# Rewriting the routed-expert phase as a software pipeline over experts, with new waits and PSUM banks on all five engines

A Trainium2 kernel in raw Bass, reviewed for correctness before it was run.

## The reference

~~~python
import numpy as np
import jax
import jax.numpy as jnp
def _softmax(x, axis=-1):
    return jax.nn.softmax(x, axis=axis)
def _gelu(x):
    return jax.nn.gelu(x, approximate=True)
def _silu(x):
    return jax.nn.silu(x)
def _sigmoid(x):
    return jax.nn.sigmoid(x)
def _layernorm(x, axis=-1, eps=1e-05):
    m = jnp.mean(x, axis=axis, keepdims=True)
    v = jnp.var(x, axis=axis, keepdims=True)
    return (x - m) / jnp.sqrt(v + eps)
def _scatter_add(tgt, idx, src, axis=0):
    return tgt.at[idx].add(src)
def _segment_sum(src, seg, n):
    return jax.ops.segment_sum(src, seg, n)
kernel_name = 'mk_adaln_d1_jaxref_r4_4acef3'
def setup_inputs(seed: int=0):
    np.random.seed(seed)
    _w = jnp.asarray
    def _L0_attn_setup():
        import jax, jax.numpy as jnp
        import numpy as np
        import math
        D_MODEL = 512
        NUM_HEADS = 16
        HEAD_DIM = D_MODEL // NUM_HEADS
        key = jax.random.key(seed)
        k_x, k_wqkv, k_bqkv, k_wo, k_bo = jax.random.split(key, 5)
        B, S = (2, 512)
        scale = 1.0 / math.sqrt(D_MODEL)
        return {'x': jax.random.normal(k_x, (B, S, D_MODEL), dtype=jnp.float32), 'w_qkv': jax.random.normal(k_wqkv, (3 * D_MODEL, D_MODEL), dtype=jnp.float32) * scale, 'b_qkv': jax.random.normal(k_bqkv, (3 * D_MODEL,), dtype=jnp.float32) * 0.01, 'w_out': jax.random.normal(k_wo, (D_MODEL, D_MODEL), dtype=jnp.float32) * scale, 'b_out': jax.random.normal(k_bo, (D_MODEL,), dtype=jnp.float32) * 0.01}
    _L0_attn_in = _L0_attn_setup()
    def _L0_ffn_setup():
        import jax, jax.numpy as jnp
        import numpy as np
        H = 512
        F = 352
        E = 64
        TOP_K = 6
        CAP = 128
        SCALE = 1.0
        F_SH = 2 * F
        B, S = (1, 512)
        key = jax.random.key(seed)
        ks = jax.random.split(key, 8)
        s = 0.02
        return {'hidden_states': jax.random.normal(ks[0], (B, S, H), jnp.float32), 'gate_w': jax.random.normal(ks[1], (E, H), jnp.float32) * s, 'w_gate': jax.random.normal(ks[2], (E, H, F), jnp.float32) * s, 'w_up': jax.random.normal(ks[3], (E, H, F), jnp.float32) * s, 'w_down': jax.random.normal(ks[4], (E, F, H), jnp.float32) * s, 'sh_gate': jax.random.normal(ks[5], (F_SH, H), jnp.float32) * s, 'sh_up': jax.random.normal(ks[6], (F_SH, H), jnp.float32) * s, 'sh_down': jax.random.normal(ks[7], (H, F_SH), jnp.float32) * s}
    _L0_ffn_in = _L0_ffn_setup()
    _L0_c = _w((lambda *s: np.random.randn(*s).astype(np.float32) * 0.05)(2, 512))
    _L0_wmod = _w((lambda *s: np.random.randn(*s).astype(np.float32) * 0.05)(512, 6 * 512) * 512 ** (-0.5))
    _d = {'L0_attn_x': _L0_attn_in['x'], 'L0_attn_w_qkv': _L0_attn_in['w_qkv'], 'L0_attn_b_qkv': _L0_attn_in['b_qkv'], 'L0_attn_w_out': _L0_attn_in['w_out'], 'L0_attn_b_out': _L0_attn_in['b_out'], 'L0_ffn_gate_w': _L0_ffn_in['gate_w'], 'L0_ffn_w_gate': _L0_ffn_in['w_gate'], 'L0_ffn_w_up': _L0_ffn_in['w_up'], 'L0_ffn_w_down': _L0_ffn_in['w_down'], 'L0_ffn_sh_gate': _L0_ffn_in['sh_gate'], 'L0_ffn_sh_up': _L0_ffn_in['sh_up'], 'L0_ffn_sh_down': _L0_ffn_in['sh_down'], 'L0_c': _L0_c, 'L0_wmod': _L0_wmod}
    _x0 = _d['L0_attn_x']
    _d['L0_attn_x'] = jax.random.normal(jax.random.fold_in(jax.random.key(seed), 1), (2, 1024, 512), dtype=_x0.dtype)
    del _x0
    return _d
def reference(L0_attn_x, L0_attn_w_qkv, L0_attn_b_qkv, L0_attn_w_out, L0_attn_b_out, L0_ffn_gate_w, L0_ffn_w_gate, L0_ffn_w_up, L0_ffn_w_down, L0_ffn_sh_gate, L0_ffn_sh_up, L0_ffn_sh_down, L0_c, L0_wmod):
    def _L0_attn_ref(x, w_qkv, b_qkv, w_out, b_out):
        import jax, jax.numpy as jnp
        import numpy as np
        import math
        D_MODEL = 512
        NUM_HEADS = 16
        HEAD_DIM = D_MODEL // NUM_HEADS
        B, S, D = x.shape
        H, Hd = (NUM_HEADS, HEAD_DIM)
        qkv = jnp.einsum('bsd,ed->bse', x, w_qkv) + b_qkv
        qkv = qkv.reshape(B, S, 3, H, Hd)
        q = jnp.transpose(qkv[:, :, 0], (0, 2, 1, 3))
        k = jnp.transpose(qkv[:, :, 1], (0, 2, 1, 3))
        v = jnp.transpose(qkv[:, :, 2], (0, 2, 1, 3))
        scores = jnp.einsum('bhqd,bhkd->bhqk', q, k) / math.sqrt(Hd)
        causal = jnp.triu(jnp.full((S, S), -jnp.inf, dtype=scores.dtype), k=1)
        scores = scores + causal[None, None]
        attn = jax.nn.softmax(scores, axis=-1)
        out = jnp.einsum('bhqk,bhkd->bhqd', attn, v)
        out = jnp.transpose(out, (0, 2, 1, 3)).reshape(B, S, D)
        return jnp.einsum('bsd,ed->bse', out, w_out) + b_out
    def _L0_ffn_ref(hidden_states, gate_w, w_gate, w_up, w_down, sh_gate, sh_up, sh_down):
        import jax, jax.numpy as jnp
        import numpy as np
        H = 512
        F = 352
        E = 64
        TOP_K = 6
        CAP = 128
        SCALE = 1.0
        F_SH = 2 * F
        B, S = (1, 512)
        b, s, _ = hidden_states.shape
        x = hidden_states.reshape(-1, H)
        T = x.shape[0]
        logits = x.astype(jnp.float32) @ gate_w.astype(jnp.float32).T
        scores = jax.nn.softmax(logits, axis=-1)
        topk_w, topk_idx = jax.lax.top_k(scores, TOP_K)
        topk_w = topk_w * SCALE
        eid = topk_idx.reshape(-1)
        x_exp = jnp.repeat(x, TOP_K, axis=0)
        order = jnp.argsort(eid)
        eid_s = eid[order]
        counts = jnp.bincount(eid, length=E)
        starts = jnp.cumsum(counts) - counts
        pos = jnp.arange(T * TOP_K) - starts[eid_s]
        valid = pos < CAP
        pos_c = jnp.where(valid, pos, CAP)
        buf = jnp.zeros((E, CAP + 1, H), x.dtype).at[eid_s, pos_c].set(x_exp[order])
        g = jax.nn.silu(jnp.einsum('ech,ehf->ecf', buf, w_gate))
        u = jnp.einsum('ech,ehf->ecf', buf, w_up)
        d = jnp.einsum('ecf,efh->ech', g * u, w_down)
        out_s = jnp.where(valid[:, None], d[eid_s, pos_c], 0.0)
        out_exp = jnp.zeros_like(out_s).at[order].set(out_s)
        y = jnp.einsum('tkh,tk->th', out_exp.reshape(T, TOP_K, H), topk_w)
        y = y.astype(x.dtype).reshape(b, s, H)
        gs = jax.nn.silu(hidden_states @ sh_gate.T)
        us = hidden_states @ sh_up.T
        y = y + gs * us @ sh_down.T
        return y
    x = L0_attn_x
    mod = (_silu(L0_c) @ L0_wmod).reshape(L0_c.shape[0], 6, 1, -1)
    sa, ca, ga, sb, cb, gb = (mod[:, 0], mod[:, 1], mod[:, 2], mod[:, 3], mod[:, 4], mod[:, 5])
    ga = (2 * (ga >= 0) - 1) * jnp.maximum(jnp.abs(ga), 0.25)
    gb = (2 * (gb >= 0) - 1) * jnp.maximum(jnp.abs(gb), 0.25)
    h = _layernorm(x, axis=-1) * (1 + ca) + sa
    x = x + ga * _L0_attn_ref(h, L0_attn_w_qkv, L0_attn_b_qkv, L0_attn_w_out, L0_attn_b_out)
    h = _layernorm(x, axis=-1) * (1 + cb) + sb
    x = x + gb * _L0_ffn_ref(h, L0_ffn_gate_w, L0_ffn_w_gate, L0_ffn_w_up, L0_ffn_w_down, L0_ffn_sh_gate, L0_ffn_sh_up, L0_ffn_sh_down)
    return x
_drawn_inputs = setup_inputs
def setup_inputs(seed=0):
    import zlib
    import numpy as np
    out = dict(_drawn_inputs(seed))
    spreads = {}
    factors = {'L0_attn_b_qkv': 8.0,
     'L0_attn_b_out': 8.0,
     'L0_ffn_gate_w': 8.0,
     'L0_ffn_w_gate': 8.0,
     'L0_ffn_w_up': 8.0,
     'L0_ffn_w_down': 8.0,
     'L0_ffn_sh_gate': 4.014,
     'L0_ffn_sh_up': 3.924,
     'L0_ffn_sh_down': 3.919}
    for name, (base, spread) in spreads.items():
        noise = np.random.default_rng([zlib.crc32(name.encode()), seed]).standard_normal(out[name].shape)
        drawn = base * np.exp(spread * noise) if base else spread * noise
        out[name] = jnp.asarray(drawn.astype(out[name].dtype))
    for name, factor in factors.items():
        out[name] = (out[name] * factor).astype(out[name].dtype)
    return out
~~~

## The kernel before

This version passed the check below.

Parts that the change does not touch are left out, as marked.

~~~python
from contextlib import ExitStack
import concourse.bass as bass
from concourse import mybir
P = 128
F32 = mybir.dt.float32
BF16 = mybir.dt.bfloat16
U32 = mybir.dt.uint32
ACT = mybir.ActivationFunctionType
ALU = mybir.AluOpType
AX_X = mybir.AxisListType.X
B, S, D = 2, 1024, 512
T = B * S
KD = D // P
NT = T // P
TB = S // P
H, HD = 16, 32
HG = P // HD
NG = H // HG
GT = 4
GN = GT * P
E, F, TOPK, CAP = 64, 352, 6, 128
FC = -(-F // P)
FR = F - (FC - 1) * P
FS = 2 * F
SC = -(-FS // P)
SR = FS - (SC - 1) * P
TD = T + P
EPS = 1e-5
SCALE = float(HD) ** -0.5
MASKED = 1e30
DROPPED = float(1 << 20)
SA, CA, GA, SB, CB, GB = range(6)
START, DSTART = 1, 16
UNROLL = 4
def build(nc, x, wqkv, bqkv, wo, bo, gatew, wgu, wd, shgu, shd, c, wmod, out):
    x_rows = x.rearrange("(t p) d -> p t d", p=P)
    out_rows = out.rearrange("(t p) d -> p t d", p=P)
    h2_dram = nc.dram_tensor("h2_dram", [TD, D], F32, kind="Internal").ap()
    y_dram = nc.dram_tensor("y_dram", [TD, D], F32, kind="Internal").ap()
    slot_dram = nc.dram_tensor("slot_dram", [CAP * E, 2], F32, kind="Internal").ap()
# ... lines 41 to 43 left out
    with ctx:
        def sb(name, shape, dt=F32):
            return ctx.enter_context(nc.sbuf_tensor(name, shape, dt))
        def sem(name):
            return ctx.enter_context(nc.semaphore(name))
        def wait_alone(eng, what, value):
            eng.wait_ge(what, value)
            eng.nop(nofuse=True)
        psum = ctx.enter_context(nc.psum_tensor("psum", [P, 8, 512], F32))
# ... lines 53 to 68 left out
        used = [0]
        def carve(shape, dt=F32, at=None):
            n = 1
            for s in shape[1:]:
# ... lines 73 to 120 left out
        ROW_SRC = (CB, SB, GB)
        with nc.Block() as block:
# ... lines 123 to 144 left out
            @block.gpsimd
            def _(pool):
                nc.gpsimd.iota(iota_e[:, :], [[1, E]], base=0, channel_multiplier=0,
                               allow_small_or_imprecise_dtypes=True).then_inc(const_g, 1)
                nc.gpsimd.iota(tok_id[:, :], [[P, GT]], base=0, channel_multiplier=1,
                               allow_small_or_imprecise_dtypes=True).then_inc(const_g, 1)
                nc.gpsimd.iota(empty[:, :, 0], [[0, E]], base=T, channel_multiplier=1,
                               allow_small_or_imprecise_dtypes=True).then_inc(const_g, 1)
                pool.wait_ge(const_v, 5)
                nc.gpsimd.affine_select(out=ident[:, :], in_=ident[:, :], compare_op=ALU.not_equal, fill=1.0,
                                        base=0, pattern=[[-1, P]], channel_multiplier=1).then_inc(const_g, 1)
# ... lines 156 to 160 left out
                nc.gpsimd.affine_select(out=before_bf[:, :], in_=ones_bf[:, :], compare_op=ALU.is_gt, fill=0.0,
                                        base=0, pattern=[[1, P]], channel_multiplier=-1).then_inc(const_g, 1)
                pool.dma_start(h2_rows[:, NT, :], zeros).then_inc(scattered, 16)
                pool.dma_start(y_rows[:, NT, :], zeros).then_inc(added, 16)
                pool.wait_ge(scattered, 16)
                pool.wait_ge(added, 16)
            @block.tensor
            def _(pe):
# ... lines 169 to 199 left out
            def _(act):
                act.sem_inc(h_out, START)
                act.wait_ge(small_in, 48)
                nc.scalar.activation(cs, cT, ACT.Silu).then_inc(c_silu, 1)
                with act.Fori(0, B) as b:
                    act.wait_ge(ln_var, b + 1)
                    nc.scalar.activation(std, var, ACT.Sqrt).then_inc(ln_std, 1)
                    act.wait_ge(mod_fix, 5)
                    for n in range(2):
                        act.wait_ge(h_mm, START + b * 2 + n + 1)
                        for k in range(KD):
                            nc.scalar.activation(hT[:, k, bass.ds(b * S + n * GN, GN)], psum[:, n * KD + k, :],
                                                 ACT.Identity, bias=modT[:, SA, k, bass.ds(b, 1)],
                                                 scale=modT[:, CA, k, bass.ds(b, 1)]).then_inc(h_out, 1)
            @block.vector
            def _(dve):
                nc.vector.memset(ident[:, :], 0.0).then_inc(const_v, 1)
                nc.vector.memset(ident_bf[:, :], 0.0).then_inc(const_v, 1)
                nc.vector.memset(mask_bf[:, :], 0.0).then_inc(const_v, 1)
# ... lines 219 to 232 left out
                for w in (GA, GB):
                    nc.vector.tensor_scalar(clamp, modT[:, w, :, :], -0.25, None, ALU.min).then_inc(mod_fix, 1)
                    nc.vector.tensor_scalar(cT, modT[:, w, :, :], 0.0, None, ALU.is_ge).then_inc(mod_fix, 1)
                    nc.vector.tensor_scalar(modT[:, w, :, :], modT[:, w, :, :], 0.25, None, ALU.max)\
                        .then_inc(mod_fix, 1)
# ... lines 238 to 242 left out
                    dve.wait_ge(mod_fix, fixed)
                    nc.vector.tensor_tensor(modT[:, w, :, :], modT[:, w, :, :], cT, ALU.mult).then_inc(mod_fix, 1)
                    fixed += 1
                    dve.wait_ge(mod_fix, fixed)
# ... lines 247 to 251 left out
                for n in range(3 * B):
                    r, b = divmod(n, B)
                    for k in range(KD):
# ... lines 255 to 257 left out
                        nc.vector.tensor_scalar(diag[m % 2], ident[:, :], modT[:, ROW_SRC[r], k, b:b + 1], None,
                                                ALU.mult).then_inc(diag_ready, 1)
                for n in range(3 * B):
                    dve.wait_ge(row_mm, (n + 1) * KD)
                    nc.vector.tensor_copy(rowsB[:, n // B, n % B, :], psum[:, 1 + n, :]).then_inc(row_out, 1)
                with dve.Fori(0, B) as b:
# ... lines 264 to 269 left out
                    dve.wait_ge(ln_v, b * 17 + 16)
                    nc.vector.tensor_scalar(var, mv[:, :, 1], EPS, None, ALU.add).then_inc(ln_var, 1)
                    dve.wait_ge(ln_std, b + 1)
                    nc.vector.reciprocal(rstd, std).then_inc(ln_v, 1)
                    dve.wait_ge(ln_v, b * 17 + 17)
                    for t in range(TB):
# ... lines 276 to 278 left out
                        nc.vector.tensor_scalar(xn[:, n, t % GT, :], xs[:, b * TB + t, :], mv[:, t, 0:1],
                                                rstd[:, t:t + 1], ALU.subtract, ALU.mult).then_inc(xn_ready, 1)
        used[0] = 0
        wg = carve([P, KD * 3, P])
# ... lines 283 to 305 left out
        BANKS = (4, 5)
        O_BANKS = (6, 7)
        units = [(i, h) for i in range(TB) for h in range(HG)]
        NU = len(units)
        uses = [("q", 0), ("q", 1), ("k", 0), ("k", 1), ("v", 0), ("v", 1), ("vt", 0), ("vt", 1)]
        QKV_USES = len(uses)
# ... lines 312 to 317 left out
        PER = len(uses) // 2
        assert len(uses) % 2 == 0
        def s_bank(n):
            return psum[:, 2 * (n % 2):2 * (n % 2) + 2, :].rearrange("p a b -> p (a b)")
        def empty_bank(eng, mine, it, m):
            if m % 2 != mine:
                return
            what = uses[m]
            eng.wait_ge(t_ready[mine], it * PER + m // 2 + 1)
            src = psum[:, BANKS[mine], :]
            if what[0] in "qkv" and len(what[0]) == 1:
# ... lines 329 to 336 left out
            else:
                if what[0] == "vt":
                    dst = v[:, what[1] * 4:what[1] * 4 + 4, :].rearrange("p a b -> p (a b)")
                else:
                    _, i, h, j0 = what
                    w = (min(i + 1, j0 + 4) - j0) * P
                    if h == 0 and j0 == 0 and i >= 2 or (i >= 2 and m % 2 == mine):
                        eng.wait_ge(pv_done, it * TB + i - 1)
                    dst = pT[:, i % 2, h, j0 * P:j0 * P + w]
                    src = psum[:, BANKS[mine], 0:w]
# ... lines 347 to 349 left out
        with nc.Block() as block:
# ... lines 351 to 464 left out
            def _(dve):
                dve.sem_inc(t_free[1], START)
                dve.sem_inc(o_done, START)
                nc.vector.tensor_scalar(bqs, bq[:, 0, :], -SCALE, None, ALU.mult).then_inc(bqs_ready, 1)
                dve.wait_ge(bqs_ready, 1)
                def lows(it, n):
# ... lines 471 to 476 left out
                def combine(it, i, b, g):
# ... lines 478 to 482 left out
                    nc.vector.tensor_tensor(oT[:, g, bass.ds(b * S + i * P, P)], psum[:, bank, 0:P],
                                            rden_T[:, i % 2, :], ALU.mult).then_inc(o_done, 1)
                with dve.Fori(0, B) as b:
                    with dve.Fori(0, NG) as g:
# ... lines 487 to 587 left out
        NGRP = T // GN
        HB = S // GN
        with nc.Block() as block:
            @block.sync
            def _(sp):
# ... lines 593 to 599 left out
                with sp.Fori(0, NGRP) as it:
                    sp.wait_ge(h2_ready, it * GT + GT)
                    sp.dma_start(h2_rows[:, bass.ds(it * GT, GT), :], h2).then_inc(h2_out, 16)
                sp.wait_ge(h2_out, DSTART + 16 * NGRP)
            @block.gpsimd
            def _(pool):
                with pool.Fori(0, NGRP) as it:
                    wait_alone(pool, dest_ready, it + 1)
                    for t in range(GT):
                        for k in range(TOPK):
                            pool.indirect_dma_start(
                                out=slot_dram, out_offset=bass.IndirectOffsetOnAxis(ap=dest_u[:, t, k:k + 1], axis=0),
                                in_=entry[:, t, k, :], in_offset=None, bounds_check=CAP * E - 1,
                                oob_is_err=False).then_inc(scattered, 16)
                pool.wait_ge(scattered, DSTART + NGRP * GT * TOPK * 16)
            @block.tensor
            def _(pe):
                pe.wait_ge(w3_in, 80)
                with pe.Fori(0, NGRP) as it:
# ... lines 619 to 645 left out
                    def gate_up(f):
                        if f >= 2:
                            pe.wait_ge(gu_done, it * SC + f - 1)
                        for half in range(2 if f < SC - 1 else 1):
                            for k in range(KD):
                                last = nc.tensor.matmul(psum[:, (f % 2) * 2 + half, :],
                                                        sgu[:, k * (2 * SC - 1) + 2 * f + half, :], h2T[:, k, :],
                                                        start=(k == 0), stop=(k == KD - 1))
                        last.then_inc(gu_mm, 1)
# ... lines 655 to 657 left out
                    for t in range(GT):
                        nc.tensor.matmul(psum[:, 5, t * E:(t + 1) * E], before_bf[:, :], picked[:, t, :],
                                         start=True, stop=False)
                        for u in range(t):
                            nc.tensor.matmul(psum[:, 5, t * E:(t + 1) * E], ones_bf[:, :], picked[:, u, :],
                                             start=False, stop=False)
                        last = nc.tensor.matmul(psum[:, 5, t * E:(t + 1) * E], ones_bf[:, :], carry_bf[:, :],
                                                start=False, stop=True)
                    last.then_inc(pos_mm, 1)
                    for f in range(2, SC):
                        gate_up(f)
                    pe.wait_ge(gu_done, it * SC + SC)
                    for t in range(GT):
                        if t >= 2:
                            pe.wait_ge(sd_done, START + it * GT + t - 1)
                        for f in range(SC):
                            rows = P if f < SC - 1 else SR
                            last = nc.tensor.matmul(psum[:, 6 + t % 2, :], guS[0:rows, f, t * P:(t + 1) * P],
                                                    sd[0:rows, f, :], start=(f == 0), stop=(f == SC - 1))
                        last.then_inc(sd_mm, 1)
            @block.scalar
            def _(act):
                act.wait_ge(bg_ready, 1)
                with act.Fori(0, B) as b:
                    with act.Fori(0, HB) as m:
                        it = b * HB + m
                        act.wait_ge(h2_out, DSTART + it * 16)
                        for j in (0, 2):
                            act.wait_ge(y_mm, it * KD + j + 1)
                            nc.scalar.activation(yT[:, j, :], psum[:, j, :], ACT.Identity,
                                                 bias=boga[:, j, bass.ds(b, 1)],
                                                 scale=modT[:, GA, j, bass.ds(b, 1)]).then_inc(y_act, 1)
                        act.wait_ge(l2_var, it + 1)
                        nc.scalar.activation(std3, var3, ACT.Sqrt).then_inc(l2_std, 1)
# ... lines 692 to 696 left out
                        for f in range(SC):
                            act.wait_ge(gu_mm, it * SC + f + 1)
                            if f >= 2:
                                act.wait_ge(gu_done, it * SC + f - 1)
                            rows = P if f < SC - 1 else SR
                            nc.scalar.activation(silu[0:rows, f % 2, :], psum[0:rows, (f % 2) * 2, :], ACT.Silu)\
                                .then_inc(gu_silu, 1)
            @block.vector
            def _(dve):
                dve.sem_inc(sd_done, START)
                for b in range(B):
                    i_ = nc.vector.tensor_tensor(boga[:, :, b], boT[:, :], modT[:, GA, :, b], ALU.mult)
                nc.vector.memset(carry[:, :], 0.0)
                nc.vector.memset(carry_bf[:, :], 0.0).then_inc(bg_ready, 1)
                dve.wait_ge(bg_ready, 1)
                with dve.Fori(0, B) as b:
                    with dve.Fori(0, HB) as m:
                        it = b * HB + m
                        dve.wait_ge(h2_out, DSTART + it * 16)
                        for j in (1, 3):
                            dve.wait_ge(y_mm, it * KD + j + 1)
                            nc.vector.tensor_scalar(yT[:, j, :], psum[:, j, :], modT[:, GA, j, bass.ds(b, 1)],
                                                    boga[:, j, bass.ds(b, 1)], ALU.mult, ALU.add).then_inc(y_dve, 1)
                        N2 = 3 * GT + 1
                        for t in range(GT):
                            xt = xs[:, bass.ds(it * GT + t, 1), :].rearrange("p a d -> p (a d)")
                            dve.wait_ge(yt_mm, it * GT + t + 1)
                            nc.vector.tensor_tensor(xt, xt, psum[:, 4 + t, :], ALU.add).then_inc(x1_done, 1)
                            wait_alone(dve, x1_done, it * GT + t + 1)
                            nc.vector.bn_stats(stats3[:, t, :], xt).then_inc(l2_v, 1)
# ... lines 727 to 729 left out
                        dve.wait_ge(l2_v, it * N2 + 2 * GT)
                        nc.vector.tensor_scalar(var3, mv3[:, :, 1], EPS, None, ALU.add).then_inc(l2_var, 1)
                        dve.wait_ge(l2_std, it + 1)
                        nc.vector.reciprocal(rstd3, std3).then_inc(l2_v, 1)
                        dve.wait_ge(l2_v, it * N2 + 2 * GT + 1)
                        for t in range(GT):
                            xt = xs[:, bass.ds(it * GT + t, 1), :].rearrange("p a d -> p (a d)")
                            r1 = rowsB[:, 0, bass.ds(b, 1), :].rearrange("p a d -> p (a d)")
                            r2 = rowsB[:, 1, bass.ds(b, 1), :].rearrange("p a d -> p (a d)")
                            nc.vector.scalar_tensor_tensor(out=x_mod[:, t % 2, :], in0=xt, scalar=mv3[:, t, 0:1], in1=r1,
                                                           op0=ALU.subtract, op1=ALU.mult).then_inc(l2_v, 1)
                            dve.wait_ge(l2_v, it * N2 + 2 * GT + 2 + t)
                            nc.vector.scalar_tensor_tensor(out=h2[:, t, :], in0=x_mod[:, t % 2, :],
                                                           scalar=rstd3[:, t:t + 1], in1=r2,
                                                           op0=ALU.mult, op1=ALU.add).then_inc(h2_ready, 1)
                        dve.wait_ge(h2t_mm, it + 1)
                        for k in (1, 3):
                            nc.vector.tensor_copy(h2T[:, k, :], psum[:, k, :]).then_inc(h2t_dve, 1)
                        NR = 22
                        step = [0]
                        def then(ins):
                            step[0] += 1
                            ins.then_inc(r_v, 1)
                            wait_alone(dve, r_v, it * NR + step[0])
                        lg = psum[:, 4, 0:GT * E].rearrange("p (t e) -> p t e", e=E)
                        dve.wait_ge(lg_mm, it + 1)
# ... lines 756 to 759 left out
                        dve.wait_ge(r_exp, it + 1)
                        then(nc.vector.tensor_reduce(lsum, lexp, AX_X, ALU.add))
                        then(nc.vector.reciprocal(lrec, lsum))
                        then(nc.vector.tensor_tensor(lexp, lexp,
                                                     lrec.rearrange("p (t o) -> p t o", o=1).broadcast_to([P, GT, E]),
                                                     ALU.mult))
                        wait_alone(dve, scattered, DSTART + it * GT * TOPK * 16)
                        for t in range(GT):
                            i_ = nc.vector.max(top[:, t, :], lexp[:, t, :])
# ... lines 769 to 778 left out
                        then(i_)
                        with nc.allow_low_precision(reason="zeros and ones, exact in bfloat16"):
                            for t in range(GT):
                                i_ = nc.vector.tensor_reduce(picked[:, t, :], hot[:, t].rearrange("p k e -> p e k"),
                                                             AX_X, ALU.add)
                        i_.then_inc(pick_ready, 1)
                        dve.wait_ge(pick_ready, it + 1)
                        then(nc.vector.tensor_reduce(gsum[:, :], picked[:, :, :].rearrange("p t e -> p e t"), AX_X,
                                                     ALU.add))
                        then(nc.vector.tensor_tensor(carry[:, :], carry[:, :], gsum[:, :], ALU.add))
                        dve.wait_ge(pos_mm, it + 1)
                        then(nc.vector.tensor_copy(carry_bf[:, :], carry[:, :]))
                        for t in range(GT):
                            i_ = nc.vector.tensor_tensor(
                                hot_pos[:, t], hot[:, t],
                                psum[:, 5, t * E:(t + 1) * E].rearrange("p (o e) -> p o e", o=1)
                                .broadcast_to([P, TOPK, E]), ALU.mult)
                        then(i_)
                        for t in range(GT):
                            i_ = nc.vector.tensor_reduce(pos_k[:, t, :], hot_pos[:, t], AX_X, ALU.add)
                        then(i_)
                        then(nc.vector.tensor_scalar(over[:, :, :], pos_k[:, :, :], float(CAP), DROPPED, ALU.is_ge,
                                                     ALU.mult))
                        then(nc.vector.scalar_tensor_tensor(out=dest[:, :, :], in0=pos_k[:, :, :], scalar=float(E),
                                                            in1=top_f[:, :, 0:TOPK], op0=ALU.mult, op1=ALU.add))
                        then(nc.vector.tensor_tensor(dest[:, :, :], dest[:, :, :], over[:, :, :], ALU.add))
                        then(nc.vector.tensor_copy(dest_u[:, :, :], dest[:, :, :]))
                        then(nc.vector.tensor_copy(entry[:, :, :, 1], top[:, :, 0:TOPK]))
                        then(nc.vector.tensor_copy(
                            entry[:, :, :, 0],
                            tok_id[:, :].rearrange("p (t o) -> p t o", o=1).broadcast_to([P, GT, TOPK])))
                        nc.vector.tensor_scalar(tok_id[:, :], tok_id[:, :], float(GN), None, ALU.add)\
                            .then_inc(dest_ready, 1)
                        assert step[0] <= NR
                        for _ in range(NR - step[0]):
                            dve.sem_inc(r_v, 1)
                        for f in range(SC):
                            dve.wait_ge(gu_silu, it * SC + f + 1)
                            rows = P if f < SC - 1 else SR
                            up = psum[:, (f % 2) * 2 + 1, :] if f < SC - 1 else psum[SR:SR + SR, (f % 2) * 2, :]
                            nc.vector.tensor_tensor(guS[0:rows, f, :], silu[0:rows, f % 2, :], up, ALU.mult)\
                                .then_inc(gu_done, 1)
                        for t in range(GT):
                            xt = xs[:, bass.ds(it * GT + t, 1), :].rearrange("p a d -> p (a d)")
                            r3 = rowsB[:, 2, bass.ds(b, 1), :].rearrange("p a d -> p (a d)")
                            dve.wait_ge(sd_mm, it * GT + t + 1)
                            nc.vector.tensor_tensor(x_mod[:, t % 2, :], psum[:, 6 + t % 2, :], r3, ALU.mult)\
                                .then_inc(sd_tmp, 1)
                            dve.wait_ge(sd_tmp, it * GT + t + 1)
                            nc.vector.tensor_tensor(xt, xt, x_mod[:, t % 2, :], ALU.add).then_inc(sd_done, 1)
        used[0] = 0
        NW = KD * 2 * F
        WORDS = NW + FC * D
        whole = [hT[:, :, :].rearrange("p k t -> p (k t)"), oT[:, :, :].rearrange("p k t -> p (k t)")]
        wbuf = [whole[0][:, 0:WORDS], whole[1][:, 0:WORDS], carve([P, WORDS]), carve([P, WORDS])]
        wgu_s = [w[:, 0:NW].rearrange("p (k f) -> p k f", k=KD) for w in wbuf]
        wd_s = [w[:, NW:WORDS].rearrange("p (k d) -> p k d", k=FC) for w in wbuf]
        rest = [whole[0][:, WORDS:KD * T], whole[1][:, WORDS:KD * T]]
        xe = [carve([P, D]) for _ in range(UNROLL)]
        dsc = [carve([P, D]) for _ in range(UNROLL)]
        xeT = [rest[0][:, 0:D].rearrange("p (k c) -> p k c", k=KD),
               rest[0][:, D:2 * D].rearrange("p (k c) -> p k c", k=KD)]
        sil = [rest[0][:, 2 * D:2 * D + F], rest[0][:, 2 * D + F:2 * D + 2 * F]]
        gu = [rest[1][:, 0:F], rest[1][:, F:2 * F]]
        guT = [rest[1][:, 2 * F:2 * F + FC * P].rearrange("p (k c) -> p k c", k=FC),
               rest[1][:, 2 * F + FC * P:2 * F + 2 * FC * P].rearrange("p (k c) -> p k c", k=FC)]
        slots = carve([P, E, 2])
        slot_tok = sb("slot_tok", [P, E], U32)
        idx = [sb(f"idx{u}", [P, 1], U32) for u in range(UNROLL)]
        slots_in = sem("slots_in")
        tok_ready = sem("tok_ready")
        w_in = [sem(f"w_in{u}") for u in range(UNROLL)]
        idx_ready = sem("idx_ready")
        xe_in = [sem(f"xe_in{u}") for u in range(UNROLL)]
        xt_mm = sem("xt_mm")
        xt_out = sem("xt_out")
        g_mm = sem("g_mm")
        u_mm = sem("u_mm")
        silu_done = sem("silu_done")
        gu_out = sem("gu_out")
        gt_mm = sem("gt_mm")
        gt_out = sem("gt_out")
        d_mm = sem("d_mm")
        d_out = sem("d_out")
        with nc.Block() as block:
            @block.sync
            def _(sp):
                sp.dma_start(slots, slot_dram.rearrange("(p e) w -> p e w", e=E)).then_inc(slots_in, 16)
                with sp.Fori(0, E // UNROLL) as i:
                    for u in range(UNROLL):
                        sp.wait_ge(d_mm, START + i * UNROLL)
                        e = i * UNROLL + u
                        sp.dma_start(wgu_s[u], wgu[e].rearrange("p (k f) -> p k f", k=KD)).then_inc(w_in[u], 16)
                        sp.dma_start(wd_s[u][:, 0:FC - 1, :],
                                     wd[e, 0:(FC - 1) * P, :].rearrange("(k p) d -> p k d", p=P)).then_inc(w_in[u], 16)
                        sp.dma_start(wd_s[u][0:FR, FC - 1, :], wd[e, (FC - 1) * P:F, :]).then_inc(w_in[u], 16)
            @block.gpsimd
            def _(pool):
                pool.wait_ge(tok_ready, 1)
                with pool.Fori(0, E // UNROLL) as i:
                    for u in range(UNROLL):
                        wait_alone(pool, added, DSTART + i * UNROLL * 16)
                        nc.gpsimd.tensor_copy(idx[u][:, :], slot_tok[:, bass.ds(i * UNROLL + u, 1)])\
                            .then_inc(idx_ready, 1)
                        pool.wait_ge(idx_ready, i * UNROLL + u + 1)
                        wait_alone(pool, xt_mm, START + i * UNROLL)
                        pool.indirect_dma_start(
                            out=xe[u], out_offset=None, in_=h2_dram,
                            in_offset=bass.IndirectOffsetOnAxis(ap=idx[u][:, 0:1], axis=0),
                            bounds_check=TD - 1, oob_is_err=True).then_inc(xe_in[u], 16)
                    for u in range(UNROLL):
                        pool.wait_ge(d_out, START + i * UNROLL + u + 1)
                        wait_alone(pool, added, DSTART + (i * UNROLL + u) * 16)
                        pool.indirect_dma_start(
                            out=y_dram, out_offset=bass.IndirectOffsetOnAxis(ap=idx[u][:, 0:1], axis=0),
                            in_=dsc[u], in_offset=None, compute_op=ALU.add,
                            bounds_check=TD - 1, oob_is_err=True).then_inc(added, 16)
                pool.wait_ge(added, DSTART + E * 16)
            @block.tensor
            def _(pe):
                pe.sem_inc(d_mm, START)
                pe.sem_inc(xt_mm, START)
                with pe.Fori(0, E // UNROLL) as i:
                    for u in range(UNROLL):
                        e = i * UNROLL + u
                        pe.wait_ge(xe_in[u], i * 16 + 16)
                        pe.wait_ge(xt_out, START + e)
                        for k in range(KD):
                            last = nc.tensor.transpose(psum[:, 0, k * P:(k + 1) * P], xe[u][:, k * P:(k + 1) * P],
                                                       ident[:, :])
                        last.then_inc(xt_mm, 1)
                        pe.wait_ge(w_in[u], i * 48 + 48)
                        pe.wait_ge(xt_out, START + e + 1)
                        pe.wait_ge(gu_out, START + e)
                        for half, s in ((0, g_mm), (1, u_mm)):
                            for k in range(KD):
                                last = nc.tensor.matmul(psum[:, 2 + half, 0:F], xeT[u % 2][:, k, :],
                                                        wgu_s[u][:, k, half * F:(half + 1) * F],
                                                        start=(k == 0), stop=(k == KD - 1))
                            last.then_inc(s, 1)
                        pe.wait_ge(gu_out, START + e + 1)
                        pe.wait_ge(gt_out, START + e)
                        for k in range(FC):
                            w = P if k < FC - 1 else FR
                            last = nc.tensor.transpose(psum[0:w, 4, k * P:(k + 1) * P], gu[u % 2][:, k * P:k * P + w],
                                                       ident[:, :])
                        last.then_inc(gt_mm, 1)
                        pe.wait_ge(gt_out, START + e + 1)
                        pe.wait_ge(d_out, START + e)
                        for k in range(FC):
                            w = P if k < FC - 1 else FR
                            last = nc.tensor.matmul(psum[:, 6, :], guT[u % 2][0:w, k, :], wd_s[u][0:w, k, :],
                                                    start=(k == 0), stop=(k == FC - 1))
                        last.then_inc(d_mm, 1)
            @block.scalar
            def _(act):
                act.sem_inc(d_out, START)
                act.wait_ge(tok_ready, 1)
                with act.Fori(0, E // UNROLL) as i:
                    for u in range(UNROLL):
                        e = i * UNROLL + u
                        act.wait_ge(g_mm, e + 1)
                        nc.scalar.activation(sil[u % 2], psum[:, 2, 0:F], ACT.Silu).then_inc(silu_done, 1)
                        act.wait_ge(d_mm, START + e + 1)
                        act.wait_ge(added, DSTART + i * UNROLL * 16)
                        nc.scalar.activation(dsc[u], psum[:, 6, :], ACT.Copy, scale=slots[:, bass.ds(e, 1), 1])\
                            .then_inc(d_out, 1)
            @block.vector
            def _(dve):
                dve.sem_inc(xt_out, START)
                dve.sem_inc(gu_out, START)
                dve.sem_inc(gt_out, START)
                dve.wait_ge(slots_in, 16)
                nc.vector.tensor_copy(slot_tok[:, :], slots[:, :, 0]).then_inc(tok_ready, 1)
                with dve.Fori(0, E // UNROLL) as i:
                    for u in range(UNROLL):
                        e = i * UNROLL + u
                        dve.wait_ge(xt_mm, START + e + 1)
                        nc.vector.tensor_copy(xeT[u % 2].rearrange("p k c -> p (k c)"), psum[:, 0, :])\
                            .then_inc(xt_out, 1)
                        dve.wait_ge(silu_done, e + 1)
                        dve.wait_ge(u_mm, e + 1)
                        nc.vector.tensor_tensor(gu[u % 2], sil[u % 2], psum[:, 3, 0:F], ALU.mult).then_inc(gu_out, 1)
                        dve.wait_ge(gt_mm, e + 1)
                        nc.vector.tensor_copy(guT[u % 2][:, 0:FC - 1, :],
                                              psum[:, 4, 0:(FC - 1) * P].rearrange("p (k c) -> p k c", c=P))
                        nc.vector.tensor_copy(guT[u % 2][0:FR, FC - 1, :], psum[0:FR, 4, (FC - 1) * P:FC * P])\
                            .then_inc(gt_out, 1)
        used[0] = 0
        yt = [carve([P, GT, D]) for _ in range(2)]
        y_in = [sem("y_in0"), sem("y_in1")]
        f_tmp = sem("f_tmp")
        f_done = sem("f_done")
        stored = sem("stored")
        with nc.Block() as block:
            @block.sync
            def _(sp):
                for n in range(NGRP):
                    if n >= 2:
                        sp.wait_ge(f_done, n - 1)
                    sp.dma_start(yt[n % 2], y_rows[:, n * GT:(n + 1) * GT, :]).then_inc(y_in[n % 2], 16)
            @block.scalar
            def _(act):
                for n in range(NGRP):
                    act.wait_ge(f_done, n + 1)
                    act.dma_start(out_rows[:, n * GT:(n + 1) * GT, :], xs[:, n * GT:(n + 1) * GT, :])\
                        .then_inc(stored, 16)
                act.wait_ge(stored, 16 * NGRP)
            @block.vector
            def _(dve):
                for n in range(NGRP):
                    dve.wait_ge(y_in[n % 2], 16 * (n // 2 + 1))
                    for t in range(GT):
                        i_ = nc.vector.tensor_tensor(yt[n % 2][:, t, :], yt[n % 2][:, t, :],
                                                     rowsB[:, 2, n // HB, :], ALU.mult)
                    i_.then_inc(f_tmp, 1)
                    dve.wait_ge(f_tmp, n + 1)
                    nc.vector.tensor_tensor(xs[:, n * GT:(n + 1) * GT, :], xs[:, n * GT:(n + 1) * GT, :], yt[n % 2],
                                            ALU.add).then_inc(f_done, 1)
def lay_out(a):
    import numpy as np
    def per_partition(v):
        return np.ascontiguousarray(np.moveaxis(v.reshape(*v.shape[:-1], -1, P), -1, 0))
    E_ = {}
    E_["x"] = a["L0_attn_x"].reshape(T, D)
    w = a["L0_attn_w_qkv"].reshape(3, NG, P, KD, P)
    E_["wqkv"] = w.transpose(1, 4, 3, 0, 2).reshape(NG, P, KD * 3 * P)
    E_["bqkv"] = a["L0_attn_b_qkv"].reshape(3, NG, P).transpose(2, 0, 1)
    E_["wo"] = a["L0_attn_w_out"].reshape(D, KD, P).transpose(2, 1, 0)
    E_["bo"] = per_partition(a["L0_attn_b_out"])
    E_["gatew"] = a["L0_ffn_gate_w"].reshape(E, KD, P).transpose(2, 1, 0)
    g = a["L0_ffn_w_gate"].reshape(E, KD, P, F)
    u = a["L0_ffn_w_up"].reshape(E, KD, P, F)
    E_["wgu"] = np.concatenate([g, u], axis=3).transpose(0, 2, 1, 3).reshape(E, P, KD * 2 * F)
    E_["wd"] = a["L0_ffn_w_down"]
    cols = []
    for f in range(SC):
        r = slice(f * P, min(FS, (f + 1) * P))
        cols += [a["L0_ffn_sh_gate"][r], a["L0_ffn_sh_up"][r]]
    s = np.concatenate(cols, axis=0)
    E_["shgu"] = s.reshape(2 * FS, KD, P).transpose(2, 1, 0).reshape(P, KD * 2 * FS)
    E_["shd"] = a["L0_ffn_sh_down"].T
    E_["c"] = a["L0_c"].reshape(B, KD, P).transpose(2, 1, 0)
    E_["wmod"] = a["L0_wmod"].reshape(KD, P, 6, D).transpose(2, 1, 0, 3)
    return {k: np.ascontiguousarray(v) for k, v in E_.items()}
def kernel(**inputs):
    import numpy as _np
# ... lines 1026 to 1029 left out
    args = {k: nc.dram_tensor(k, v.shape, mybir.dt.from_np(v.dtype), kind="ExternalInput").ap()
            for k, v in arrays.items()}
    o = nc.dram_tensor("out", [T, D], F32, kind="ExternalOutput").ap()
    build(nc, out=o, **args)
    r = _run(nc, [arrays], core_ids=[0])
    return r.results[0]["out"].reshape(B, S, D)
~~~

## The change

The routed-expert phase worked through experts in groups of four, and each engine stalled at group boundaries and between the stages of one expert. The rewrite staggers the stages. While the gate and up products of expert e run, the hidden transpose and down product of e-1 and the row transpose of e+1 fill the TensorE queue, and gathers run three experts ahead. The first and last groups are peeled into straight code so that waits with no predecessor, and look-ahead steps for experts that do not exist, drop out. The START pre-increments disappear, and the down product alternates between two PSUM banks.

~~~diff
--- before.py
+++ after.py
@@ -859,112 +859,164 @@
         gt_mm = sem("gt_mm")
         gt_out = sem("gt_out")
         d_mm = sem("d_mm")
         d_out = sem("d_out")
+        def wait_for(eng, what, value):
+            if not isinstance(value, int) or value > 0:
+                eng.wait_ge(what, value)
+        def over_experts(eng, step):
+            for u in range(UNROLL):
+                step(0, u)
+            with eng.Fori(1, E // UNROLL - 1) as i:
+                for u in range(UNROLL):
+                    step(i, u)
+            for u in range(UNROLL):
+                step(E // UNROLL - 1, u)
+        def exists(e):
+            return not isinstance(e, int) or 0 <= e < E
         with nc.Block() as block:
             @block.sync
             def _(sp):
                 sp.dma_start(slots, slot_dram.rearrange("(p e) w -> p e w", e=E)).then_inc(slots_in, 16)
-                with sp.Fori(0, E // UNROLL) as i:
-                    for u in range(UNROLL):
-                        sp.wait_ge(d_mm, START + i * UNROLL)
-                        e = i * UNROLL + u
-                        sp.dma_start(wgu_s[u], wgu[e].rearrange("p (k f) -> p k f", k=KD)).then_inc(w_in[u], 16)
-                        sp.dma_start(wd_s[u][:, 0:FC - 1, :],
-                                     wd[e, 0:(FC - 1) * P, :].rearrange("(k p) d -> p k d", p=P)).then_inc(w_in[u], 16)
-                        sp.dma_start(wd_s[u][0:FR, FC - 1, :], wd[e, (FC - 1) * P:F, :]).then_inc(w_in[u], 16)
+                def step(i, u):
+                    e = i * UNROLL + u
+                    wait_for(sp, d_mm, e - UNROLL + 1)
+                    rows = wgu[e] if isinstance(e, int) else wgu[bass.ds(e, 1)].rearrange("a p c -> p (a c)")
+                    sp.dma_start(wgu_s[u], rows.rearrange("p (k f) -> p k f", k=KD)).then_inc(w_in[u], 16)
+                    sp.dma_start(wd_s[u][:, 0:FC - 1, :],
+                                 wd[e, 0:(FC - 1) * P, :].rearrange("(k p) d -> p k d", p=P)).then_inc(w_in[u], 16)
+                    sp.dma_start(wd_s[u][0:FR, FC - 1, :], wd[e, (FC - 1) * P:F, :]).then_inc(w_in[u], 16)
+                over_experts(sp, step)
             @block.gpsimd
             def _(pool):
+                def gather(e, u):
+                    if not exists(e):
+                        return
+                    copied = idx_ready
+                    nc.gpsimd.tensor_copy(idx[u][:, :], slot_tok[:, bass.ds(e, 1)]).then_inc(copied, 1)
+                    pool.wait_ge(copied, e + 1)
+                    wait_for(pool, xt_mm, e - UNROLL + 1)
+                    if not isinstance(e, int):
+                        pool.nop(nofuse=True)
+                    pool.indirect_dma_start(
+                        out=xe[u], out_offset=None, in_=h2_dram,
+                        in_offset=bass.IndirectOffsetOnAxis(ap=idx[u][:, 0:1], axis=0),
+                        bounds_check=TD - 1, oob_is_err=True).then_inc(xe_in[u], 16)
+                def step(i, u):
+                    e = i * UNROLL + u
+                    wait_alone(pool, added, DSTART + e * 16)
+                    gather(e + UNROLL - 1, (u + UNROLL - 1) % UNROLL)
+                    wait_alone(pool, d_out, e + 1)
+                    pool.indirect_dma_start(
+                        out=y_dram, out_offset=bass.IndirectOffsetOnAxis(ap=idx[u][:, 0:1], axis=0),
+                        in_=dsc[u], in_offset=None, compute_op=ALU.add,
+                        bounds_check=TD - 1, oob_is_err=True).then_inc(added, 16)
                 pool.wait_ge(tok_ready, 1)
-                with pool.Fori(0, E // UNROLL) as i:
-                    for u in range(UNROLL):
-                        wait_alone(pool, added, DSTART + i * UNROLL * 16)
-                        nc.gpsimd.tensor_copy(idx[u][:, :], slot_tok[:, bass.ds(i * UNROLL + u, 1)])\
-                            .then_inc(idx_ready, 1)
-                        pool.wait_ge(idx_ready, i * UNROLL + u + 1)
-                        wait_alone(pool, xt_mm, START + i * UNROLL)
-                        pool.indirect_dma_start(
-                            out=xe[u], out_offset=None, in_=h2_dram,
-                            in_offset=bass.IndirectOffsetOnAxis(ap=idx[u][:, 0:1], axis=0),
-                            bounds_check=TD - 1, oob_is_err=True).then_inc(xe_in[u], 16)
-                    for u in range(UNROLL):
-                        pool.wait_ge(d_out, START + i * UNROLL + u + 1)
-                        wait_alone(pool, added, DSTART + (i * UNROLL + u) * 16)
-                        pool.indirect_dma_start(
-                            out=y_dram, out_offset=bass.IndirectOffsetOnAxis(ap=idx[u][:, 0:1], axis=0),
-                            in_=dsc[u], in_offset=None, compute_op=ALU.add,
-                            bounds_check=TD - 1, oob_is_err=True).then_inc(added, 16)
+                for u in range(UNROLL - 1):
+                    gather(u, u)
+                over_experts(pool, step)
                 pool.wait_ge(added, DSTART + E * 16)
             @block.tensor
             def _(pe):
-                pe.sem_inc(d_mm, START)
-                pe.sem_inc(xt_mm, START)
-                with pe.Fori(0, E // UNROLL) as i:
-                    for u in range(UNROLL):
-                        e = i * UNROLL + u
-                        pe.wait_ge(xe_in[u], i * 16 + 16)
-                        pe.wait_ge(xt_out, START + e)
-                        for k in range(KD):
-                            last = nc.tensor.transpose(psum[:, 0, k * P:(k + 1) * P], xe[u][:, k * P:(k + 1) * P],
-                                                       ident[:, :])
-                        last.then_inc(xt_mm, 1)
-                        pe.wait_ge(w_in[u], i * 48 + 48)
-                        pe.wait_ge(xt_out, START + e + 1)
-                        pe.wait_ge(gu_out, START + e)
-                        for half, s in ((0, g_mm), (1, u_mm)):
-                            for k in range(KD):
-                                last = nc.tensor.matmul(psum[:, 2 + half, 0:F], xeT[u % 2][:, k, :],
-                                                        wgu_s[u][:, k, half * F:(half + 1) * F],
-                                                        start=(k == 0), stop=(k == KD - 1))
-                            last.then_inc(s, 1)
-                        pe.wait_ge(gu_out, START + e + 1)
-                        pe.wait_ge(gt_out, START + e)
-                        for k in range(FC):
-                            w = P if k < FC - 1 else FR
-                            last = nc.tensor.transpose(psum[0:w, 4, k * P:(k + 1) * P], gu[u % 2][:, k * P:k * P + w],
-                                                       ident[:, :])
-                        last.then_inc(gt_mm, 1)
-                        pe.wait_ge(gt_out, START + e + 1)
-                        pe.wait_ge(d_out, START + e)
-                        for k in range(FC):
-                            w = P if k < FC - 1 else FR
-                            last = nc.tensor.matmul(psum[:, 6, :], guT[u % 2][0:w, k, :], wd_s[u][0:w, k, :],
-                                                    start=(k == 0), stop=(k == FC - 1))
-                        last.then_inc(d_mm, 1)
+                def turn_rows(e, i, u):
+                    if not exists(e):
+                        return
+                    pe.wait_ge(xe_in[u], i * 16 + 16)
+                    wait_for(pe, xt_out, e)
+                    for k in range(KD):
+                        last = nc.tensor.transpose(psum[:, 0, k * P:(k + 1) * P], xe[u][:, k * P:(k + 1) * P],
+                                                   ident[:, :])
+                    last.then_inc(xt_mm, 1)
+                def half(e, u, up):
+                    for k in range(KD):
+                        last = nc.tensor.matmul(psum[:, 2 + up, 0:F], xeT[u % 2][:, k, :],
+                                                wgu_s[u][:, k, up * F:(up + 1) * F],
+                                                start=(k == 0), stop=(k == KD - 1))
+                    last.then_inc(u_mm if up else g_mm, 1)
+                def turn_hidden(e, u):
+                    if not exists(e):
+                        return
+                    pe.wait_ge(gu_out, e + 1)
+                    wait_for(pe, gt_out, e)
+                    for k in range(FC):
+                        w = P if k < FC - 1 else FR
+                        last = nc.tensor.transpose(psum[0:w, 1, k * P:(k + 1) * P], gu[u % 2][:, k * P:k * P + w],
+                                                   ident[:, :])
+                    last.then_inc(gt_mm, 1)
+                def down(e, u):
+                    if not exists(e):
+                        return
+                    pe.wait_ge(gt_out, e + 1)
+                    wait_for(pe, d_out, e - 1)
+                    for k in range(FC):
+                        w = P if k < FC - 1 else FR
+                        last = nc.tensor.matmul(psum[:, 4 + u % 2, :], guT[u % 2][0:w, k, :], wd_s[u][0:w, k, :],
+                                                start=(k == 0), stop=(k == FC - 1))
+                    last.then_inc(d_mm, 1)
+                def step(i, u):
+                    e = i * UNROLL + u
+                    pe.wait_ge(w_in[u], i * 48 + 48)
+                    pe.wait_ge(xt_out, e + 1)
+                    wait_for(pe, silu_done, e)
+                    half(e, u, 0)
+                    turn_hidden(e - 1, (u - 1) % UNROLL)
+                    turn_rows(e + 1, i + (u + 1) // UNROLL, (u + 1) % UNROLL)
+                    wait_for(pe, gu_out, e)
+                    half(e, u, 1)
+                    down(e - 1, (u - 1) % UNROLL)
+                turn_rows(0, 0, 0)
+                over_experts(pe, step)
+                turn_hidden(E - 1, (E - 1) % UNROLL)
+                down(E - 1, (E - 1) % UNROLL)
             @block.scalar
             def _(act):
-                act.sem_inc(d_out, START)
+                def weigh(e, u):
+                    if not exists(e):
+                        return
+                    act.wait_ge(d_mm, e + 1)
+                    wait_for(act, added, DSTART + (e - UNROLL + 1) * 16 if not isinstance(e, int) or e >= UNROLL
+                             else 0)
+                    nc.scalar.activation(dsc[u], psum[:, 4 + u % 2, :], ACT.Copy, scale=slots[:, bass.ds(e, 1), 1])\
+                        .then_inc(d_out, 1)
+                def step(i, u):
+                    e = i * UNROLL + u
+                    act.wait_ge(g_mm, e + 1)
+                    wait_for(act, gu_out, e - 1)
+                    nc.scalar.activation(sil[u % 2], psum[:, 2, 0:F], ACT.Silu).then_inc(silu_done, 1)
+                    weigh(e - 1, (u - 1) % UNROLL)
                 act.wait_ge(tok_ready, 1)
-                with act.Fori(0, E // UNROLL) as i:
-                    for u in range(UNROLL):
-                        e = i * UNROLL + u
-                        act.wait_ge(g_mm, e + 1)
-                        nc.scalar.activation(sil[u % 2], psum[:, 2, 0:F], ACT.Silu).then_inc(silu_done, 1)
-                        act.wait_ge(d_mm, START + e + 1)
-                        act.wait_ge(added, DSTART + i * UNROLL * 16)
-                        nc.scalar.activation(dsc[u], psum[:, 6, :], ACT.Copy, scale=slots[:, bass.ds(e, 1), 1])\
-                            .then_inc(d_out, 1)
+                over_experts(act, step)
+                weigh(E - 1, (E - 1) % UNROLL)
             @block.vector
             def _(dve):
-                dve.sem_inc(xt_out, START)
-                dve.sem_inc(gu_out, START)
-                dve.sem_inc(gt_out, START)
+                def keep_rows(e, u):
+                    if not exists(e):
+                        return
+                    dve.wait_ge(xt_mm, e + 1)
+                    wait_for(dve, u_mm, e - 1)
+                    nc.vector.tensor_copy(xeT[u % 2].rearrange("p k c -> p (k c)"), psum[:, 0, :]).then_inc(xt_out, 1)
+                def keep_hidden(e, u):
+                    if not exists(e):
+                        return
+                    dve.wait_ge(gt_mm, e + 1)
+                    wait_for(dve, d_mm, e - 1)
+                    nc.vector.tensor_copy(guT[u % 2][:, 0:FC - 1, :],
+                                          psum[:, 1, 0:(FC - 1) * P].rearrange("p (k c) -> p k c", c=P))
+                    nc.vector.tensor_copy(guT[u % 2][0:FR, FC - 1, :], psum[0:FR, 1, (FC - 1) * P:FC * P])\
+                        .then_inc(gt_out, 1)
+                def step(i, u):
+                    e = i * UNROLL + u
+                    keep_hidden(e - 1, (u - 1) % UNROLL)
+                    keep_rows(e + 1, (u + 1) % UNROLL)
+                    dve.wait_ge(silu_done, e + 1)
+                    dve.wait_ge(u_mm, e + 1)
+                    wait_for(dve, gt_mm, e - 1)
+                    nc.vector.tensor_tensor(gu[u % 2], sil[u % 2], psum[:, 3, 0:F], ALU.mult).then_inc(gu_out, 1)
                 dve.wait_ge(slots_in, 16)
                 nc.vector.tensor_copy(slot_tok[:, :], slots[:, :, 0]).then_inc(tok_ready, 1)
-                with dve.Fori(0, E // UNROLL) as i:
-                    for u in range(UNROLL):
-                        e = i * UNROLL + u
-                        dve.wait_ge(xt_mm, START + e + 1)
-                        nc.vector.tensor_copy(xeT[u % 2].rearrange("p k c -> p (k c)"), psum[:, 0, :])\
-                            .then_inc(xt_out, 1)
-                        dve.wait_ge(silu_done, e + 1)
-                        dve.wait_ge(u_mm, e + 1)
-                        nc.vector.tensor_tensor(gu[u % 2], sil[u % 2], psum[:, 3, 0:F], ALU.mult).then_inc(gu_out, 1)
-                        dve.wait_ge(gt_mm, e + 1)
-                        nc.vector.tensor_copy(guT[u % 2][:, 0:FC - 1, :],
-                                              psum[:, 4, 0:(FC - 1) * P].rearrange("p (k c) -> p k c", c=P))
-                        nc.vector.tensor_copy(guT[u % 2][0:FR, FC - 1, :], psum[0:FR, 4, (FC - 1) * P:FC * P])\
-                            .then_inc(gt_out, 1)
+                keep_rows(0, 0)
+                over_experts(dve, step)
+                keep_hidden(E - 1, (E - 1) % UNROLL)
         used[0] = 0
         yt = [carve([P, GT, D]) for _ in range(2)]
         y_in = [sem("y_in0"), sem("y_in1")]
         f_tmp = sem("f_tmp")
~~~

## The check

The check is the build for the chip, then a run in the instruction-level simulator with its race detector on. The run must end, and the outputs must be finite and agree with the reference within bounds. The ways it can end:

A. it passes
B. a data race: two accesses to the same memory (SBUF, PSUM or DRAM) that nothing orders, a PSUM bank conflict among them
C. a semaphore race: a wait that different increments can meet, or an increment or clear that is not ordered with a wait and can change what the wait sees
D. deadlock or hang: instructions wait on each other for ever, whether the build finds the cycle, the simulator stops, or the run times out
E. NaN or inf turns up in an output or on the way
F. wrong values: finite, but they differ from the reference by more than the check allows
G. a read of memory that was never written or still holds another tile's data, or an access out of bounds
H. the build refuses the kernel: no space, an operand or instruction that the hardware rules do not allow, or a check of the builder such as low-precision accumulation
I. the chip stops the program with an error

## The review, before the run

**Semaphore base values.** The `sem_inc(..., START)` calls for `d_mm`, `xt_mm`, `d_out`, `xt_out`, `gu_out` and `gt_out` are gone, and the waits in this block drop START with them. `added` still begins at 16 from the zero-fill DMA, and its waits keep `DSTART`. `wait_for` drops only integer values of 0 or less. The looped part starts at e = 4, where every wait value is positive.

**PSUM banks.**
- Bank 0: `turn_rows(e)` waits `xt_out >= e`, so the copy of e-1 is finished.
- Bank 1: `turn_hidden(e)` waits `gt_out >= e`.
- Bank 2: `half(e, u, 0)` waits `silu_done >= e`.
- Bank 3: `half(e, u, 1)` waits `gu_out >= e`.
- Banks 4 and 5: `down(e)` waits `d_out >= e - 1`, so `weigh(e-2)` has read the same bank.

Each bank holds one accumulation group at a time, so no `start` clears a live neighbour. Every reader waits for the producer's count e+1.

**Two-deep SBUF buffers.**
- `xeT`: `keep_rows(e)` waits `u_mm >= e - 1`. The up half of e-2 is done, and its gate half precedes it in TensorE order.
- `sil`: waits `gu_out >= e - 1`.
- `gu`: waits `gt_mm >= e - 1`.
- `guT`: waits `d_mm >= e - 1`.

All four name expert e-2, which is the right distance.

**Four-deep buffers.**
- Weights wait `d_mm >= e - 3`, so `down(e-4)` is done.
- `xe` waits `xt_mm >= e - 3`.
- `dsc[u]` waits `added >= 16 + (e-3)*16`, so scatter e-4 is done. At e = 3, reached from the loop at e = 4, this is 16 and already met.
- `idx`: step e overwrites the buffer of e-1 only after `wait_alone(pool, added, DSTART + e * 16)`. The gather that used that index finished earlier, through `xe_in`, TensorE and `d_out`.

**DMA counts.** Scatter e is issued only after all scatters to e-1 are complete, so two scatters never feed `added` together. `w_in[u]` gains 48 per trip and is awaited at `i * 48 + 48`. `xe_in[u]` gains 16, and the argument `i + (u + 1) // UNROLL` gives 32 for expert 4. `idx_ready` reaches e+1 after gather e, because gathers run in order 0 to 63.

**Deadlock.** In TensorE step e, `down(e-1)` needs `gt_out >= e`. That comes from `keep_hidden(e-1)` at the head of VectorE step e, which needs the `turn_hidden(e-1)` already issued in that TensorE step. `keep_rows(e+1)` needs `turn_rows(e+1)`, which also comes before `down`. `turn_rows(e+1)` needs a gather from pool step e-2, issued there before the wait on `d_out`. ScalarE's `weigh(e-1)` follows its own SiLU of e. No cycle appears.

**Ends.** `exists` removes experts -1 and 64 to 66. The looped trips run i = 1 to 14, so the look-ahead gather reaches at most 62. The drains issue `turn_hidden(63)`, `keep_hidden(63)`, `down(63)` and `weigh(63)`. Pool finally waits for 16 + 64*16 = 1040, which 64 scatters deliver.

**Layout and numerics.** Shapes and dtypes are unchanged. The last hidden chunk still uses 96 rows on both sides. The order of additions into `y_dram` is still by expert.

**Least trusted place.** Two spots depend on the builder. `wgu[bass.ds(e, 1)].rearrange("a p c -> p (a c)")` merges a size-one axis whose stride is not adjacent to `c`. That is harmless if size-one axes are skipped. In the peeled groups, `gather` puts constant waits directly before an indirect DMA without the `nop(nofuse=True)`. The looped path, with register values, keeps it. Constant waits are the plainer case, and the order of the waits is unchanged.

Chances: A 83%, B 3%, C 2%, D 3%, E 1%, F 1%, G 1%, H 5%, I 1%.

Forecast: A.

## The result

The version passed the check.

## Which parts matter

Each of these was run through the same check:

- the change without its part at lines 867 to 895 (from `with sp.Fori(0, E // UNROLL) as i:`) of the kernel before: deadlocked ("DeadlockException: Deadlock detected! / simulate(): machine quiescent with 18 timeline(s) still parked — deadlock: /   core 0 I-3268: parked on SemWait { wait: SyncWait { sync_type: semaphore, id: 175, ant_name: Some("xt_mm"), wait_mode: sem_ge_reg, wait_value: None, wait_reg: Some("Pool_tmp_3264") }, receive_overhead_ns: 8 }")
- the change without its part at lines 899 to 966 (from `pe.sem_inc(d_mm, START)`) of the kernel before: failed with a data race ("RaceCondition: Single-core race (core 0) / WRITE(hT) without proper synchronization with prior op WRITE(hT) that updates w_in0 to 16, but this WRITE only waited on w_in0 >= 0. Both are SDMA packets (numbered per (queue, engine) ring, over the whole run, in the order their producers registered them): prior is packets on HWDGE queue of SP (qSPDynamicHW) engines 0,1,2,3,4,5,6,7,8,9,10,11,12,13,14,15 (#48 on engine 0); current is packets on HWDGE queue of SP (qSPDynamicHW) engines 0,1,2,3,4,5,6,7,8,9,10,11,12,13,14,15 (#60 on engine 0): same ring (engine 0),")

## Why

The version passed with the race detector on. The two runs with a part left out show one point: START cannot be dropped in the sync and gpsimd bodies alone, or in the other three bodies alone. The rest below is read from the code.

**START, first run.** Without the new sync and gpsimd parts, the old Pool body stands beside the new TensorE body.
- In Pool code, `wait_alone(pool, xt_mm, START + i * UNROLL)` comes before the first gather. On trip 0 it asks for 1.
- In TensorE code, `turn_rows(0, 0, 0)` comes first. It waits `pe.wait_ge(xe_in[u], i * 16 + 16)` and only then increments `xt_mm`.
- So Pool waits for a transpose that needs the gather Pool has not issued. The message names exactly an `xt_mm` wait with a Pool register.
- The old `sp.wait_ge(d_mm, START + i * UNROLL)` would also ask for 1 before the first weight load. The message printed does not show it.

**START, second run.** Lines 899 to 966 span the TensorE, ScalarE and VectorE bodies, so these stayed old beside new sync and gpsimd code.
- The old `pe.sem_inc(d_mm, START)` sets `d_mm` to 1 at once. The new `wait_for(sp, d_mm, e - UNROLL + 1)` asks for 1 at e = 4, so it is met before expert 0 has finished.
- Expert 4's load then enters the buffer in `hT` with nothing ordering it after expert 0's load. The detector reported two unordered writes of `hT`, with `w_in0` known only as >= 0.
- Packets #48 and #60 are 12 apart, which fits four experts of three DMAs, if each DMA takes one number on that ring.
- Other waits, such as `d_out >= e + 1` in Pool, would also be met one expert early there. The detector stopped before showing this.

**Weights in the passing version.** Three DMAs give 48 per trip on `w_in[u]`. TensorE waits for `i * 48 + 48` in step e, before `down(e)`. SP reloads the buffer only after `down(e)` has counted, so no later increment can fill an earlier wait.

**Two-deep buffers.** `xeT`, `sil`, `gu` and `guT` are reused at distance two. Each write waits for the reader of e-2: `u_mm`, `gu_out`, `gt_mm` and `d_mm`, all at e - 1. Other waits in the code already give the same order: VectorE meets `u_mm >= e - 1` in step e-2 and `gt_mm >= e` in step e, `half(e - 1, u, 1)` waits `gu_out >= e - 1` before `half(e, u, 0)`, and `down(e-2)` stands before `turn_hidden(e)` on TensorE. So reading does not show that asking for one less here would break the kernel (not run).

**Down product.** `wait_for(pe, d_out, e - 1)` is enough because the output alternates banks in `psum[:, 4 + u % 2, :]`. With one bank, `down(e)` could overwrite what `weigh(e-1)` still reads (not run).

**Indices and scatters.** `wait_alone(pool, added, DSTART + e * 16)` stands before `gather(e + UNROLL - 1, ...)`, which rewrites the index buffer of e-1. At that point scatter e-1 has landed. The same wait keeps accumulating scatters from overlapping. Moving the gather above it could rewrite an index still in use (not run).

**`dsc`.** `added` starts at 16, so `DSTART + (e - UNROLL + 1) * 16` means scatter e-4 is done. Without DSTART the wait would be met one scatter early (not run).

**Ends.** `exists` drops -1 and 64 to 66. The drains finish expert 63, and 16 + 64*16 = 1040 increments meet the last wait.

The evidence does not test each new wait alone, and it gives no times. The pass shows that the builder accepted the `bass.ds(e, 1)` rearrange and the constant waits without a nop. It does not show why.

## On a chip

Nothing shown says whether the pipeline is faster on a chip, or that the phase gives the same values there. The PSUM page of the Trainium skill says that two engines in one bank and quadrant at once raise an error and spoil data; here only the semaphores read from the code keep TensorE apart from the ScalarE and VectorE readers.

## The review in hindsight

The forecast was right. The deciding step was the first paragraph, which checked that every START increment removed in the block was matched by waits that dropped START, while `added` kept `DSTART`. Both part-left-out runs fail at exactly that seam: one deadlocks on a START nobody supplies, the other races on a START that the new SP wait does not expect.

The reuse distances were worked out with numbers: e-2 for the two-deep buffers and e-4 for the four-deep ones. That closed the race suspicion. The `e = 3` case of `dsc`, reached from the looped code, was also worked out rather than assumed.

One small gap: the deadlock walk leaves out SP. TensorE step e needs the weights of e, which SP loads after `down(e-4)`. That sits in TensorE step e-3, so it closes in one line, but the line is not there.

The two spots named as least trusted, the `bass.ds` rearrange and the constant waits without a nop, were accepted by the build. They were fair to name, since nothing printed settles them by reading.

## What to carry to other kernels

When semaphore pre-increments are removed or added, check every wait on that semaphore on every engine. A leftover START in a wait can deadlock the first trip, and a leftover START in an increment can let a buffer be reloaded one use early. For each rotating buffer, write down which expert's reader the wait names and compare that with the depth of the buffer.
